# A change to a kernel

A Trainium2 kernel in raw Bass. Each change is traced through the code before it is run; then its result is given, and at the end why.

## The inputs

From the reference program:

~~~python
kernel_name = 'mk_gnn_resnorm_d4_gnn_r32_5e09a2'
~~~

The reference program's inputs, by name, type and shape:

~~~text
x: float32 [3125, 128]
src: int32 [50000]
dst: int32 [50000]
edge_attr_128: float32 [50000, 128]
L0_gnn_u: float32 [1, 64]
L0_gnn_W1a: float32 [256, 256]
L0_gnn_b1a: float32 [256]
L0_gnn_W1b: float32 [256, 256]
L0_gnn_b1b: float32 [256]
L0_gnn_W2a: float32 [384, 256]
L0_gnn_b2a: float32 [256]
L0_gnn_W2b: float32 [256, 128]
L0_gnn_b2b: float32 [128]
L1_gnn_W1: float32 [128, 128]
L1_gnn_att_src1: float32 [4, 32]
L1_gnn_att_dst1: float32 [4, 32]
L1_gnn_b1: float32 [128]
L1_gnn_W2: float32 [128, 128]
L1_gnn_att_src2: float32 [1, 128]
L1_gnn_att_dst2: float32 [1, 128]
L1_gnn_b2: float32 [128]
L2_gnn_Ws0: float32 [128, 256]
L2_gnn_Wn0: float32 [128, 256]
L2_gnn_b0: float32 [256]
L2_gnn_Ws1: float32 [256, 256]
L2_gnn_Wn1: float32 [256, 256]
L2_gnn_b1: float32 [256]
L2_gnn_Ws2: float32 [256, 128]
L2_gnn_Wn2: float32 [256, 128]
L2_gnn_b2: float32 [128]
L3_gnn_mlp_w: float32 [128, 128]
L3_gnn_mlp_b: float32 [128]
L3_gnn_scale: float32 [128]
~~~

## The kernel

This version passes the check below. Parts that the changes do not touch are left out, as marked.

~~~python
from contextlib import ExitStack
import concourse.bass as bass
from concourse import mybir
F32 = mybir.dt.float32
BF16 = mybir.dt.bfloat16
I32 = mybir.dt.int32
ALU = mybir.AluOpType
ACT = mybir.ActivationFunctionType
AX_X = mybir.AxisListType.X
P = 128
N_NODES, N_EDGES, D = 3125, 50000, 128
NB = -(-N_EDGES // P)
NT = 26
NODES = NT * P
S = NB + NT - 1
# ... lines 16 to 19 left out
CH = 98
NCH = 4
BCH = S // 4
# ... lines 23 to 27 left out
HEADS = 4
assert NG % (2 * PAIRS) == 0 and NG % UNROLL == 0 and UNROLL % 2 == 0 and S % (2 * G) == 0 and NCH * CH >= NB and NCOL * COLS == NODES and S <= 512 and NT * P > N_NODES + 1
WEIGHTS = {"W1a": (2, 256), "W1bT": (2, 256), "W2a": (3, 256), "W2b": (2, 128), "gW1": (1, 128), "gW2": (1, 128),
# ... lines 31 to 38 stand in the diff
        out[name] = at
        at += n
    return out, at
W_AT, W_COLS = offsets({k: c * n for k, (c, n) in WEIGHTS.items()})
B_AT, B_COLS = offsets(BIAS_ROWS)
R_AT, R_COLS = offsets(SPREAD_ROWS)
PASSES = ["mlp", "gat1", "gat2", "sage0", "sage1", "sage2", "pool"]
# ... lines 46 to 55 stand in the diff
TABLE_PARTS = 4
NPACK = -(-NT // 4)
TERMS = (384, 448)
def fills_read(upto, who):
    return sum(f[2] == who for f in FILLS[:upto])
def packs(per):
    return [list(range(a, min(a + per, NT))) for a in range(0, NT, per)]
def program(nc, edges_i, ea_blocks, x_rows, xT_in, wpack, bpack, rpack, out):
    with ExitStack() as ctx:
        def sb(name, shape, dt=F32):
            return ctx.enter_context(nc.sbuf_tensor(name, shape, dt))
        def sem(name):
            return ctx.enter_context(nc.semaphore(name))
        table = {k: nc.dram_tensor(f"table_{k}", (NODES, ROW[k]), F32, kind="Internal").ap() for k in PASSES}
        neg_rows = nc.dram_tensor("neg_rows", (S, P), BF16, kind="Internal").ap()
        rel_rows = nc.dram_tensor("rel_rows", (S, P), BF16, kind="Internal").ap()
        ps = ctx.enter_context(nc.psum_tensor("ps", [P, 8, 512], F32))
        big = sb("big", [P, 5, NODES])
        x_sb = sb("x_sb", [P, NT, D])
        xT = sb("xT", [P, NODES])
        h_sb = sb("h_sb", [P, NT, D + 2 * HEADS])
        inv_T = sb("inv_T", [P, NODES])
        y_sb = sb("y_sb", [P, NT, D])
# ... lines 79 to 81 left out
        ident = sb("ident", [P, P])
        ones = sb("ones", [P, P])
# ... lines 84 to 87 left out
        src_idx = sb("src_idx", [P, S + 2 * G], I32)
# ... lines 89 to 93 left out
        Wc = sb("Wc", [P, 2, 256])
# ... lines 95 to 125 left out
        edges_f = part_of_big(2048, 2048).rearrange("p (k c e) -> p k c e", k=4, c=NCH)
        sel = part_of_big(4096, NCH * S).rearrange("p (c s) -> p c s", c=NCH)
        moved = part_of_big(5760, S)
# ... lines 129 to 137 left out
        moved_last = part_of_big(9160, S)
        row_b = part_of_big(8640, 4 * 2 * P // 2).bitcast(BF16).rearrange("p (q k e) -> p q k e", q=4, k=2)
        sum_T = big[:, 0:3, :]
        def sum_rows(k):
# ... lines 142 to 147 stand in the diff
        hidden = h_sb[:, :, :].rearrange("p t f -> p (t f)")[:, 0:8 * COLS].rearrange("p (k u n) -> p k u n", k=2, u=4)
        flags = y_sb[0:1, :, :].rearrange("p t f -> p (t f)")
        def neg_node(m):
# ... lines 151 to 153 left out
        def weight(name, c, m0=0, m=None):
            n = WEIGHTS[name][1]
            at = W_AT[name] + c * n + m0
            return w_sb[:, at:at + (n - m0 if m is None else m)]
        def bias_row(name, m0=0, m=None):
            at = B_AT[name] + m0
            return b_sb[0:1, at:at + (BIAS_ROWS[name] - m0 if m is None else m)]
        def spread(name):
            return r_sb[:, R_AT[name]:R_AT[name] + SPREAD_ROWS[name]]
        def over_tiles(row):
            return row.unsqueeze(1).to_broadcast([P, NT, D])
        def pick(t):
            return slice(t * P, (t + 1) * P)
        def pack_columns(u):
# ... lines 168 to 173 stand in the diff
        rows_ready_parts = sem("rows_ready_parts")
        terms_ready, leak_ready = sem("terms_ready"), sem("leak_ready")
        hp_ready, carry_ready, old_max_ready = sem("hp_ready"), sem("carry_ready"), sem("old_max_ready")
        sel_ready, cols_moved, rows_moved, tables_ready, rows_ready, rows_stored = (
            sem("sel_ready"), sem("cols_moved"), sem("rows_moved"), sem("tables_ready"), sem("rows_ready"),
            sem("rows_stored"))
        dve_link, act_link = sem("dve_link"), sem("act_link")
        fill_done, read_by = sem("fill_done"), {"act": sem("read_by_act"), "dve": sem("read_by_dve")}
        table_written = sem("table_written")
        acc_zeroed = sem("acc_zeroed")
# ... lines 184 to 191 left out
        x_ready = sem("x_ready")
        y_half, y_made, row_summed = sem("y_half"), sem("y_made"), sem("row_summed")
        squares_summed = sem("squares_summed")
# ... lines 195 to 200 stand in the diff
        out_written = sem("out_written")
        gathered = [sem("gathered0"), sem("gathered1")]
        wide_gathered = [sem(f"wide_gathered{q}") for q in range(4)]
        idx_staged, pool_tick = sem("idx_staged"), sem("pool_tick")
        onehot_ready, summed, accumulated = sem("onehot_ready"), sem("summed"), sem("accumulated")
        ea_loaded = [sem("ea_loaded0"), sem("ea_loaded1")]
# ... lines 207 to 250 left out
        block = ctx.enter_context(nc.Block())
        @block.sync
# ... lines 253 to 263 stand in the diff
                    lo, hi = (-(-len(units) * k // TABLE_PARTS) for k in (i, i + 1))
# ... lines 265 to 274 stand in the diff
                write_parts(table[k].rearrange("(t p) f -> p t f", p=P), rows_sb, per, ready)
            def load_ea(g, b, freed, at):
                if not early(g, 2):
                    sp.wait_ge(freed, at + g - 1)
                for j, blk in enumerate(step_values(mybir.EngineType.SP, block_i, g, NB - 1)):
                    sp.dma_start(ea_sb[:, b, j, :], ea_blocks[bass.ds(blk, 1), :, :].rearrange("o p e -> p (o e)"))\
                      .then_inc(ea_loaded[b], 16)
            def load_rows_of(rows_in_dram, to, loaded, g, b):
                sp.dma_start(to[:, b, :],
                             rows_in_dram[bass.ds(g * G, G), :].rearrange("s e -> (s e)").partition_broadcast(P))\
# ... lines 285 to 291 stand in the diff
                n, heads = SOFTMAX[k]
                sp.wait_ge(rows_stored, 128)
                sp.wait_ge(acc_zeroed, PASSES.index(k) + 1)
                def slot(s, b):
                    if has(s, 1):
                        if not early(s, 3):
                            sp.wait_ge(rise_ready, n * NG + s - 2)
                        load_rows_of(neg_rows, neg_b, neg_loaded, s - 1, 1 - b)
                    if has(s):
                        if not heads:
                            load_ea(s, b, taken, n * NG)
                        else:
                            if not early(s, 2):
                                sp.wait_ge(rel_ready, n * NG + s - 1)
# ... lines 306 to 318 left out
            for u, tiles in enumerate(packs(4)):
                sp.wait_ge(x_ready, 3 * NPACK + u + 1)
                at = slice(tiles[0], min(tiles[-1] + 1, full))
                if at.start < at.stop:
                    sp.dma_start(out_tiles[:, at, :], x_sb[:, at, :]).then_inc(out_written, 16)
            sp.dma_start(out[full * P:N_NODES, :], x_sb[0:N_NODES - full * P, full, :]).then_inc(out_written, 16)
            sp.wait_ge(out_written, 16 * (1 + -(-full // 4)))
        @block.gpsimd
# ... lines 327 to 333 stand in the diff
                first = base[k] // 2
                def stage(pair, to):
                    pool.tensor_copy(idx_stage[:, to, :], src_idx[:, bass.ds(pair * 2 * G, 2 * G)])\
# ... lines 337 to 369 left out
        def _(pe):
            pe.wait_ge(below_ready, 1)
            for c in range(NCH):
                mm = pe.matmul(ps[0:NT - 1, 0, 0:1], below[0:CH, c, 0:NT - 1], ones[0:CH, 0:1],
                               start=(c == 0), stop=(c == NCH - 1))
            mm.then_inc(keys_summed, 1)
# ... lines 376 to 398 stand in the diff
                    who = FILLS[n - RING][2]
                    pe.wait_ge(read_by[who], fills_read(n - RING + 1, who))
                return ps[:, n % RING, :]
            def row_products(name, per, width, terms, bias):
                for u, tiles in enumerate(packs(per)):
                    bank = fill(name, u)
                    for i, t in enumerate(tiles):
                        to = bank[:, i * width:(i + 1) * width]
                        for n, (act, w) in enumerate(terms):
                            mm = pe.matmul(to, act[:, pick(t)], w, start=(n == 0),
                                           stop=(n == len(terms) - 1 and bias is None))
                        if bias is not None:
                            mm = pe.matmul(to, ones[0:1, :], bias, start=False, stop=True)
                    mm.then_inc(fill_done, 1)
            def column_products(name, terms_of):
                for c in range(NCOL):
                    at = slice(c * COLS, (c + 1) * COLS)
                    for m in range(2):
                        bank = fill(name, 2 * c + m)
# ... lines 418 to 420 left out
                        mm.then_inc(fill_done, 1)
            def turn_rows(name, of, ready, before=0):
                for u, tiles in enumerate(packs(4)):
                    bank = fill(name, u)
                    pe.wait_ge(ready, before + u + 1)
                    for i, t in enumerate(tiles):
# ... lines 427 to 433 stand in the diff
                for k in range(2):
                    mm = pe.matmul(bank[:, 0:256], weight("W1bT", k, m * P, P), weight("W2a", 1 + k),
                                   start=(k == 0), stop=(k == 1))
                mm.then_inc(fill_done, 1)
            bank = fill("Wc", 2)
# ... lines 439 to 441 left out
            mm.then_inc(fill_done, 1)
            pe.wait_ge(att_built, 1)
            pe.matmul(fill("att", 0)[:, 0:2 * HEADS], weight("gW1T", 0), att_block[:, :], start=True, stop=True)\
# ... lines 445 to 451 stand in the diff
                        pe.wait_ge(pre_ready, g - 1)
                    pe.wait_ge(ea_loaded[b], 16 * G * (half(g, b) + 1))
                    for j in range(G):
                        mm = pe.matmul(ps[:, 2 * b + j // 2, (j % 2) * 256:(j % 2) * 256 + 256], ea_sb[:, b, j, :],
                                       weight("W1a", 1), start=True, stop=True)
                    mm.then_inc(edge_product, 1)
                if has(g, 3):
# ... lines 459 to 461 left out
                    for j in range(G):
                        if has(g, 4):
                            pe.wait_ge(accumulated, G * (g - 4) + j + 1)
# ... lines 465 to 471 stand in the diff
            for m in range(2):
                for u, tiles in enumerate(packs(4)):
                    bank = fill("mT", 7 * m + u)
                    for i, t in enumerate(tiles):
                        mm = pe.transpose(bank[:, i * P:(i + 1) * P], mean[:, t, m * P:(m + 1) * P], ident[:, :])
                    mm.then_inc(fill_done, 1)
            for u, tiles in enumerate(packs(4)):
                bank = fill("flag", u)
                for i, t in enumerate(tiles):
                    mm = pe.transpose(bank[0:1, i * P:(i + 1) * P], mean[:, t, 2 * P:2 * P + 1], ident[:, :])
                mm.then_inc(fill_done, 1)
            pe.wait_ge(read_by["act"], fills_read(FIRST_FILL["hid0"], "act"))
# ... lines 484 to 491 left out
            pe.wait_ge(read_by["act"], fills_read(FIRST_FILL["h1"], "act"))
            row_products("h1", 3, D + 2 * HEADS, [(xT, gcat["gat1"][:, :])], None)
            for u, tiles in enumerate(packs(4)):
                bank = fill("invT", u)
# ... lines 496 to 498 left out
                mm.then_inc(fill_done, 1)
            def softmax_pass(k):
# ... lines 501 to 505 left out
                def take(x, b):
# ... lines 507 to 511 left out
                    for j in range(G):
                        if heads:
                            mm = pe.transpose(ps[:, 2 + b, j * P:(j + 1) * P], rows[:, b, j, 0:D], ident[:, :])
                        else:
                            to = ps[:, b, j * P:(j + 1) * P]
# ... lines 517 to 544 left out
                def wait_for_maxima(x):
                    pe.wait_ge(max_ready, at + x + 1)
                    pe.wait_ge(dst_terms_ready, min(at + x + 3, at + NG) if isinstance(x, int) else at + x + 3)
# ... lines 548 to 593 left out
            pe.wait_ge(read_by["act"], fills_read(FIRST_FILL["gT"], "act"))
            softmax_pass("gat1")
            turn_rows("gT", lambda t: y_sb[:, t, :], g1_ready)
            pe.wait_ge(read_by["act"], fills_read(FIRST_FILL["h2"], "act"))
            row_products("h2", 3, D + 2, [(big[:, 3, :], gcat["gat2"][:, :])], None)
            pe.wait_ge(read_by["act"], fills_read(FIRST_FILL["x2T"], "act"))
            softmax_pass("gat2")
            turn_rows("x2T", lambda t: x_sb[:, t, :], x_ready, NPACK)
            def sum_pass(k, by_row):
# ... lines 603 to 606 left out
                def slot(g, q):
# ... lines 608 to 615 left out
                    for j in range(G):
                        to = ps[:, 4 + 2 * b + j // 2, (j % 2) * 256:(j % 2) * 256 + 256]
# ... lines 618 to 627 left out
            pe.wait_ge(read_by["act"], fills_read(FIRST_FILL["sh0"], "act"))
            column_products("sh0", lambda m: [(weight("Ws0", 0, m * P, P), xT),
                                              (weight("Wn0", 0, m * P, P), sum_T[:, 0, :])])
            pe.wait_ge(read_by["act"], fills_read(FIRST_FILL["p1"], "act"))
# ... lines 632 to 634 left out
            column_products("sh1", lambda m: [(weight("Ws1", 0, m * P, P), big[:, 3, :]),
                                              (weight("Ws1", 1, m * P, P), big[:, 4, :]),
                                              (ident[:, :], sum_T[:, m, :])])
            pe.wait_ge(read_by["act"], fills_read(FIRST_FILL["p2"], "act"))
            row_products("p2", 4, D, [(big[:, 0, :], weight("Wn2", 0)), (big[:, 1, :], weight("Wn2", 1))], None)
# ... lines 640 to 650 stand in the diff
            def link(ins):
                links[0] += 1
                ins.then_inc(act_link, 1)
                act.wait_ge(act_link, links[0])
# ... lines 655 to 660 stand in the diff
                act.wait_ge(fill_done, n + 1)
                return ps[:, n % RING, :]
            def copy_rows(name, per, width, to, func=ACT.Copy):
                for u, tiles in enumerate(packs(per)):
                    bank = filled(name, u)[:, 0:len(tiles) * width].rearrange("p (t f) -> p t f", f=width)
                    act.activation(to[:, tiles[0]:tiles[-1] + 1, 0:width], bank, func).then_inc(read_by["act"], 1)
            def copy_turned(name, to):
                for u, tiles in enumerate(packs(4)):
                    bank = filled(name, u)
                    act.activation(to[:, tiles[0] * P:(tiles[-1] + 1) * P], bank[:, 0:len(tiles) * P], ACT.Copy)\
# ... lines 671 to 677 stand in the diff
                for j in range(G):
                    ins = act.activation(onehot[:, b, j, :], iota[:, 0:P], ACT.Square,
                                         bias=values[:, bass.ds(x * G + j, 1)], scale=-1.0)
                ins.then_inc(squares_ready, 1)
            def mark_edges(nth, x, b):
# ... lines 683 to 689 stand in the diff
                    act.wait_ge(elu_ready, g - 1)
                act.activation(neg_part[:, b], pre[:, b], ACT.Relu, scale=-1.0).then_inc(parts_ready, 1)
                if not early(g, 2):
                    act.wait_ge(summed, g - 1)
                act.activation(pos_part[:, b, :, 0:256], pre[:, b], ACT.Relu).then_inc(parts_ready, 1)
                act.wait_ge(parts_ready, 3 * g + 2)
                act.activation(neg_part[:, b], neg_part[:, b], ACT.Exp, scale=-1.0).then_inc(parts_ready, 1)
            slots(act, mlp_slot, 0)
            for m in range(2):
                for u, tiles in enumerate(packs(4)):
                    act.activation(big[:, 3 + m, tiles[0] * P:(tiles[-1] + 1) * P],
                                   filled("mT", 7 * m + u)[:, 0:len(tiles) * P], ACT.Copy)\
                       .then_inc(read_by["act"], 1)
            for u, tiles in enumerate(packs(4)):
                act.activation(flags[:, tiles[0] * P:(tiles[-1] + 1) * P],
                               filled("flag", u)[0:1, 0:len(tiles) * P], ACT.Copy).then_inc(read_by["act"], 1)
            low_bias = small[:, 0, 0:2]
            link(act.mul(low_bias, weight("b2a", 0), -1.0))
            def low_exp(u):
                act.wait_ge(hid0_parts, 2 * u + 1)
                act.activation(neg_node(u % 4), neg_node(u % 4), ACT.Exp, scale=-1.0).then_inc(hid0_parts, 1)
            for c in range(NCOL):
                for m in range(2):
                    u = 2 * c + m
                    bank = filled("hid0", u)
                    if u >= 4:
                        act.wait_ge(hid0_ready, u - 3)
                    act.activation(neg_node(u % 4), bank[:, 0:COLS], ACT.Relu, bias=low_bias[:, m:m + 1],
                                   scale=-1.0).then_inc(hid0_parts, 1)
                    act.activation(pos_node(u % 4), bank[:, 0:COLS], ACT.Relu, bias=weight("b2a", 0)[:, m:m + 1])\
                       .then_inc(read_by["act"], 1)
                    low_exp(u)
            def norm(n):
                for u in range(NPACK):
                    act.wait_ge(centered, (n - 1) * NPACK + u + 1)
                    at = pack_columns(u)
                    act.activation(spare[:, at], y_flat[:, at], ACT.Square).then_inc(squared, 1)
                act.wait_ge(var_ready, n)
                act.activation(stat[:, 1, :], stat[:, 2, :], ACT.Sqrt).then_inc(rooted, 1)
# ... lines 729 to 732 left out
            def softmax_pass(k):
# ... lines 734 to 753 left out
                def exponentials(x, b):
# ... lines 755 to 757 left out
                    act.activation(gaps[:, b, 0, :], rise[:, b, :], ACT.Relu).then_inc(gaps_split, 1)
                    act.activation(gaps[:, b, 1, :], rise[:, b, :], ACT.Relu, scale=-1.0).then_inc(gaps_split, 1)
                    act.wait_ge(gaps_split, 2 * (at + x + 1))
                    act.activation(gaps[:, b], gaps[:, b], ACT.Exp, scale=-1.0).then_inc(exp_ready, 1)
# ... lines 762 to 778 left out
            for step in range(NPACK + 1):
                if step < NPACK:
                    at = pack_columns(step)
                    act.wait_ge(attended, step + 1)
                    act.activation(spare[:, at], y_flat[:, at], ACT.Relu, scale=-1.0).then_inc(negative_ready, 1)
                if step:
                    at = pack_columns(step - 1)
                    act.wait_ge(negative_ready, step)
                    act.activation(spare[:, at], spare[:, at], ACT.Exp, scale=-1.0).then_inc(g_low, 1)
# ... lines 788 to 792 left out
            def relu_columns(name, bias, to):
                for c in range(NCOL):
                    for m in range(2):
                        bank = filled(name, 2 * c + m)
                        act.activation(big[:, to + m, c * COLS:(c + 1) * COLS], bank[:, 0:COLS], ACT.Relu,
                                       bias=weight(bias, 0)[:, m:m + 1]).then_inc(read_by["act"], 1)
            relu_columns("sh0", "sb0", 3)
            copy_rows("p1", 2, 256, low)
            relu_columns("sh1", "sb1", 0)
# ... lines 802 to 809 stand in the diff
            links = [0]
            def link(ins):
                links[0] += 1
                ins.then_inc(dve_link, 1)
                dve.wait_ge(dve_link, links[0])
# ... lines 815 to 831 left out
            dve.tensor_copy(tile_i[:, :], ps[0:1, 1, 0:S])
            dve.tensor_scalar(tile_f[:, :], ps[:, 1, 0:S], float(P), None, ALU.mult)
            link(dve.tensor_tensor(block_f[:, :], iota[:, :], ps[:, 1, 0:S], ALU.subtract))
            dve.tensor_copy(block_i[:, :], block_f[0:1, :])
# ... lines 836 to 844 stand in the diff
            link(dve.scalar_tensor_tensor(last_rel[:, :], dst_rel[:, :], 1.0, last_f[:, :], ALU.add, ALU.mult))
            link(dve.tensor_scalar(last_rel[:, :], last_rel[:, :], -1.0, None, ALU.add))
            dve.drain().then_inc(tables_ready, 1)
            for q in range(4):
                dve.wait_ge(rows_moved, q + 1)
                bank = ps[0:BCH, 5 + q % 2, :]
                link(dve.tensor_scalar(tile_col[0:BCH, q:q + 1], bank[:, 2 * P:2 * P + 1], float(P), None, ALU.mult))
                link(dve.tensor_copy(row_f[0:BCH, q, 0, :], bank[:, P:2 * P]))
                link(dve.tensor_tensor(row_f[0:BCH, q, 0, :], bank[:, 0:P], row_f[0:BCH, q, 0, :], ALU.not_equal))
                dve.tensor_scalar(row_b[0:BCH, q, 0, :], row_f[0:BCH, q, 0, :], NEG, None, ALU.mult)
                ins = dve.tensor_scalar(row_b[0:BCH, q, 1, :], bank[:, 0:P], tile_col[0:BCH, q:q + 1], None,
                                        ALU.subtract)
# ... lines 857 to 867 stand in the diff
                                  weight("att1", 0, i, 1), None, ALU.mult).then_inc(terms_built, 1)
            dve.wait_ge(terms_built, 2)
            dve.sem_inc(att_built, 1)
            for m in range(2):
                dve.tensor_copy(Wc[:, m, :], filled("Wc", m)[:, 0:256]).then_inc(read_by["dve"], 1)
            dve.tensor_copy(bc[:, :], filled("Wc", 2)[0:1, 0:256]).then_inc(read_by["dve"], 1)
            dve.tensor_copy(gcat["gat1"][:, D:D + 2 * HEADS], filled("att", 0)[:, 0:2 * HEADS])\
               .then_inc(read_by["dve"], 1)
            dve.tensor_copy(gcat["gat2"][:, D:D + 2], filled("att", 1)[:, 0:2]).then_inc(read_by["dve"], 1)
            dve.tensor_copy(gcat["gat1"][:, 0:D], weight("gW1", 0))
            link(dve.tensor_copy(gcat["gat2"][:, 0:D], weight("gW2", 0)))
            def zero(k, what):
                dve.memset(what, 0.0).then_inc(acc_zeroed, 1)
                dve.wait_ge(acc_zeroed, PASSES.index(k) + 1)
# ... lines 882 to 885 left out
            def adding(k, g, tiles, bank_of, acc):
                def add(j):
                    to = acc(tiles[j])
# ... lines 889 to 891 left out
                    dve.tensor_tensor(to, to, bank_of(j), ALU.add).then_inc(accumulated, 1)
                return add
            def accumulate(k, g, tiles, bank_of, acc):
                add = adding(k, g, tiles, bank_of, acc)
                for j in range(G):
# ... lines 897 to 906 stand in the diff
                                 lambda t: mean[:, bass.ds(t, 1), :])
                for j in range(G):
# ... lines 909 to 933 left out
            link(dve.tensor_tensor(mean, mean, inv_row[:, :].unsqueeze(2).to_broadcast([P, NT, SUMS["mlp"]]),
                                   ALU.mult))
            dve.sem_inc(mean_ready, 1)
            for c in range(NCOL):
                for m in range(2):
                    u = 2 * c + m
                    dve.wait_ge(hid0_parts, 2 * (u + 1))
                    dve.wait_ge(read_by["act"], fills_read(FIRST_FILL["hid0"] + u + 1, "act"))
# ... lines 942 to 946 left out
            def of_pack(u):
                return slice(packs(4)[u][0], packs(4)[u][-1] + 1)
            def bank_rows(name, u):
                return filled(name, u)[:, 0:len(packs(4)[u]) * D].rearrange("p (t f) -> p t f", f=D)
            def pause(u):
# ... lines 952 to 957 left out
            def norm(n, *makers):
                first = (n - 1) * NPACK
                def sum_rows_of(u):
                    dve.wait_ge(y_made, first + u + 1)
                    dve.tensor_reduce(stat[:, 0, of_pack(u)], y_sb[:, of_pack(u), :], AX_X, ALU.add)\
                       .then_inc(row_summed, 1)
                def center(u):
                    dve.wait_ge(row_summed, first + u + 1)
                    dve.scalar_tensor_tensor(y_sb[:, of_pack(u), :], per_node(stat[:, 0, of_pack(u)]), 1.0 / D,
                                             y_sb[:, of_pack(u), :], ALU.mult, ALU.subtract).then_inc(centered, 1)
                def sum_squares(u):
                    dve.wait_ge(squared, first + u + 1)
                    dve.tensor_reduce(stat[:, 2, of_pack(u)], spare.rearrange("p (t f) -> p t f", t=NT)[:, of_pack(u), :],
                                      AX_X, ALU.add).then_inc(squares_summed, 1)
                in_packs(*makers, sum_rows_of, center, pause, sum_squares)
                dve.wait_ge(squares_summed, first + NPACK)
                dve.tensor_scalar(stat[:, 2, :], stat[:, 2, :], 1.0 / D, EPS, ALU.mult, ALU.add).then_inc(var_ready, 1)
                dve.wait_ge(rooted, n)
                link(dve.reciprocal(stat[:, 0, :], stat[:, 1, :]))
                for u in range(NPACK):
                    dve.scalar_tensor_tensor(x_sb[:, of_pack(u), :], y_sb[:, of_pack(u), :], -1.0,
                                             per_node(stat[:, 0, of_pack(u)]), ALU.mult, ALU.mult).then_inc(x_ready, 1)
                dve.wait_ge(x_ready, first + NPACK)
            def join_mlp(u):
                dve.tensor_tensor(y_sb[:, of_pack(u), :], bank_rows("out0", u), x_sb[:, of_pack(u), :], ALU.add)\
                   .then_inc(read_by["dve"], 1)
# ... lines 984 to 989 stand in the diff
                left = small[:, 0, 0:NT * heads].rearrange("p (t h) -> p t h", t=NT)
                part3 = small[:, 1, 0:NT * heads].rearrange("p (t h) -> p t h", t=NT)
# ... lines 992 to 998 left out
            def softmax_pass(k):
                n, heads = SOFTMAX[k]
                at, all_at, width = n * NG, base[k], SUMS[k]
                acc = sum_rows(k)
# ... lines 1003 to 1013 left out
                def weigh(x, b):
# ... lines 1015 to 1018 left out
                    dve.tensor_tensor(hp[:, b, :], value, gaps[:, b, 1, :], ALU.mult).then_inc(hp_ready, 1)
# ... lines 1020 to 1024 left out
                def run_products(x, b):
                    dve.wait_ge(hp_ready, at + x + 1)
                    dve.tensor_tensor_scan(w_run[:, b, :], gaps[:, b, 0, :], hp[:, b, :], w_run[:, 1 - b, G * P - 1:G * P],
                                           ALU.mult, ALU.add).then_inc(run_ready, 1)
# ... lines 1029 to 1150 left out
            dve.wait_ge(read_by["act"], fills_read(FIRST_FILL["invT"], "act"))
# ... lines 1152 to 1156 left out
            def join_elu(u):
                dve.wait_ge(positive_ready, u + 1)
                dve.scalar_tensor_tensor(y_sb[:, of_pack(u), :],
                                         spare.rearrange("p (t f) -> p t f", t=NT)[:, of_pack(u), :], -1.0,
                                         y_sb[:, of_pack(u), :], ALU.add, ALU.add).then_inc(g1_ready, 1)
            in_packs(*attention_output("gat1", softmax_pass("gat1"), "gb1"), pause, pause, positive_side, join_elu)
            dve.wait_ge(read_by["act"], fills_read(FIRST_FILL["x2T"], "act"))
            split_terms("gat2")
            def join_attention(u):
                dve.wait_ge(attended, NPACK + u + 1)
# ... lines 1167 to 1193 left out
            dve.tensor_tensor(big[:, 0, :], big[:, 0, :], inv_T[:, :], ALU.mult).then_inc(agg_scaled, 1)
# ... lines 1195 to 1199 left out
            dve.wait_ge(read_by["act"], fills_read(FIRST_FILL["out2"], "act"))
            sum_pass("sage2", True)
            by_node = sum_rows("sage2")
            def scale_sums(u):
                dve.tensor_tensor(by_node[:, of_pack(u), :], by_node[:, of_pack(u), :],
                                  per_node(inv_row[:, of_pack(u)]), ALU.mult).then_inc(sums_scaled, 1)
            def join_sage(u):
                dve.wait_ge(sums_scaled, u + 1)
                dve.tensor_tensor(y_sb[:, of_pack(u), :], bank_rows("out2", u), by_node[:, of_pack(u), :], ALU.add)\
                   .then_inc(read_by["dve"], 1)
            def add_residual(u):
                dve.wait_ge(read_by["dve"], fills_read(FIRST_FILL["out2"] + u + 1, "dve"))
                dve.scalar_tensor_tensor(y_sb[:, of_pack(u), :], y_sb[:, of_pack(u), :], 0.0, x_sb[:, of_pack(u), :],
# ... lines 1213 to 1225 stand in the diff
                dve.wait_ge(y_half, u + 1)
# ... lines 1227 to 1233 stand in the diff
    n = NCH * CH * P
    src = np.zeros(n, np.int32)
    src[:N_EDGES] = a["src"]
# ... lines 1237 to 1245 left out
    x_rows = np.zeros((NODES, D), np.float32)
    x_rows[:N_NODES] = a["x"]
    def head_last(w, axis):
        shape = list(w.shape)
        if w.shape == (HEADS, D // HEADS):
            return w.T
        cut_shape = shape[:axis] + [HEADS, D // HEADS] + shape[axis + 1:]
        return np.swapaxes(w.reshape(cut_shape), axis, axis + 1).reshape(shape)
# ... lines 1254 to 1259 left out
 "Ws0": a["L2_gnn_Ws0"], "Wn0": a["L2_gnn_Wn0"],
               "Ws1": a["L2_gnn_Ws1"], "Wn1": a["L2_gnn_Wn1"], "Ws2": a["L2_gnn_Ws2"], "Wn2": a["L2_gnn_Wn2"],
               "mlpT": a["L3_gnn_mlp_w"].T, "b2a": a["L0_gnn_b2a"].reshape(2, P).T,
               "sb0": a["L2_gnn_b0"].reshape(2, P).T, "sb1": a["L2_gnn_b1"].reshape(2, P).T}
# ... lines 1264 to 1272 stand in the diff
        "bpack": np.concatenate([bias[k].reshape(-1) for k in BIAS_ROWS]).reshape(1, -1),
        "rpack": np.concatenate([spread[k].reshape(-1) for k in SPREAD_ROWS]).reshape(1, -1),
# ... lines 1275 to 1288 left out
~~~

## The check

Each version is built for the chip and then run in the instruction-level simulator with its race detector on. The run must end, and the outputs must be finite and agree with the reference within bounds. A version can fail by a data race, a semaphore race, a deadlock, NaN or inf, wrong values, a read of memory that it has not written, or a refusal by the build. The simulator fills memory that was never written with NaN and refuses most reads of bytes that still belong to an earlier tile.

## Change 1, to the kernel above

~~~diff
--- before.py
+++ after.py
@@ -31,8 +31,8 @@
            "gW1T": (1, 128), "gW2T": (1, 128), "att1": (1, 2), "att2": (1, 2), "b1b": (1, 2),
            "Ws0": (1, 256), "Wn0": (1, 256), "Ws1": (2, 256), "Wn1": (2, 256), "Ws2": (2, 128), "Wn2": (2, 128),
            "mlpT": (1, 128), "b2a": (1, 2), "sb0": (1, 2), "sb1": (1, 2)}
-BIAS_ROWS = {"b1a": 256, "b2b": 128, "sb2": 128, "mlp_b": 128}
-SPREAD_ROWS = {"gb1": 128, "gb2": 128, "scale": 128}
+BIAS_ROWS = {"b2b": 128, "sb2": 128, "mlp_b": 128}
+SPREAD_ROWS = {"b1a": 256, "gb1": 128, "gb2": 128, "scale": 128}
 def offsets(sizes):
     at, out = 0, {}
     for name, n in sizes.items():
@@ -46,10 +46,10 @@
 ROW = {"mlp": 256, "gat1": D + HEADS, "gat2": D + 1, "sage0": 128, "sage1": 256, "sage2": 128, "pool": 128}
 SUMS = {"mlp": 2 * P + 1, "gat1": D + 2 * HEADS, "gat2": D + 2, "sage0": P, "sage1": 2 * P, "sage2": P, "pool": 2 * D}
 SOFTMAX = {"gat1": (0, HEADS), "gat2": (1, 1), "pool": (2, 0)}
-STAGES = [("Wc", 3, "dve"), ("att", 2, "dve"), ("tab0", 13, "act"), ("mT", 14, "act"), ("flag", 7, "act"),
+STAGES = [("tab0", 13, "dve"), ("Wc", 3, "dve"), ("att", 2, "dve"), ("mT", 14, "act"), ("flag", 7, "act"),
           ("hid0", 16, "act"), ("out0", 7, "dve"), ("x1T", 7, "act"), ("h1", 9, "act"), ("invT", 7, "act"),
           ("gT", 7, "act"), ("h2", 9, "act"), ("x2T", 7, "act"), ("sh0", 16, "act"), ("p1", 13, "act"),
-          ("sh1", 16, "act"), ("p2", 7, "act"), ("out2", 7, "dve"), ("aT", 7, "act"), ("mo", 7, "act")]
+          ("sh1", 16, "act"), ("p2", 7, "act"), ("out2", 7, "dve"), ("last", 14, "act")]
 FILLS = [(name, u, who) for name, n, who in STAGES for u in range(n)]
 FIRST_FILL = {name: [f[0] for f in FILLS].index(name) for name, _, _ in STAGES}
 RING = 4
@@ -142,6 +142,7 @@
             at = lo if k == "sage2" else 0
             return part_of_big(at, NT * SUMS[k]).rearrange("p (t f) -> p t f", t=NT)
         spare = big[:, 2, :]
+        big_rows = big[:, 3:5, :].rearrange("p a n -> p (a n)").rearrange("p (t f) -> p t f", t=NT)
         y_flat = y_sb[:, :, :].rearrange("p t f -> p (t f)")
         turned = y_flat[:, 0:2048].rearrange("p (b g f) -> p b g f", b=2, g=G)
         hp = y_flat[:, 2048:3072].rearrange("p (b n) -> p b n", b=2)
@@ -168,6 +169,7 @@
             tiles = packs(4)[u]
             return slice(tiles[0] * D, (tiles[-1] + 1) * D)
         edges_loaded, weights_loaded, x_loaded = sem("edges_loaded"), sem("weights_loaded"), sem("x_loaded")
+        x_rows_loaded, src_ready = sem("x_rows_loaded"), sem("src_ready")
         iotas_ready, consts_ready = sem("iotas_ready"), sem("consts_ready")
         below_ready, keys_summed, moved_ready, tiles_spread = (
             sem("below_ready"), sem("keys_summed"), sem("moved_ready"), sem("tiles_spread"))
@@ -195,6 +197,7 @@
         sums_scaled = sem("sums_scaled")
         edges_weighed, loops_weighed, loops_added, attended = (
             sem("edges_weighed"), sem("loops_weighed"), sem("loops_added"), sem("attended"))
+        totals_bounded, totals_inverted = sem("totals_bounded"), sem("totals_inverted")
         negative_ready, positive_ready = sem("negative_ready"), sem("positive_ready")
         agg_scaled = sem("agg_scaled")
         agg3_ready = sem("agg3_ready")
@@ -253,11 +256,6 @@
         def _(sp):
             sp.dma_start(edges_in[0:CH, :], edges_i).then_inc(edges_loaded, 16)
             sp.dma_start(xT[:, :], xT_in).then_inc(x_loaded, 16)
-            sp.dma_start(x_sb[:, :, :], x_rows.rearrange("(t p) f -> p t f", p=P)).then_inc(x_loaded, 16)
-            sp.wait_ge(rows_ready, 1)
-            for q in range(4):
-                sp.dma_start(neg_rows[q * BCH:(q + 1) * BCH, :], row_b[0:BCH, q, 0, :]).then_inc(rows_stored, 16)
-                sp.dma_start(rel_rows[q * BCH:(q + 1) * BCH, :], row_b[0:BCH, q, 1, :]).then_inc(rows_stored, 16)
             def write_parts(to, rows_sb, per, ready):
                 units = packs(per)
                 for i in range(TABLE_PARTS):
@@ -265,10 +263,10 @@
                     tiles = slice(units[lo][0], units[hi - 1][-1] + 1)
                     sp.wait_ge(*ready(hi - 1))
                     sp.dma_start(to[:, tiles, :], rows_sb[:, tiles, :]).then_inc(table_written, 16)
-            def write_table(k, rows_sb, stage=None, per=4, norms=0):
+            def write_table(k, rows_sb, stage=None, per=4, norms=0, who="act"):
                 if stage:
                     def ready(u):
-                        return read_by["act"], fills_read(FIRST_FILL[stage] + u + 1, "act")
+                        return read_by[who], fills_read(FIRST_FILL[stage] + u + 1, who)
                 else:
                     def ready(u):
                         return x_ready, (norms - 1) * NPACK + u + 1
@@ -285,7 +283,11 @@
                   .then_inc(loaded[b], 16)
             wide = big[:, 3:5, :].rearrange("p a n -> p (a n)").rearrange("p (t f) -> p t f", t=NT)
             low = big[:, 0:2, :].rearrange("p a n -> p (a n)").rearrange("p (t f) -> p t f", t=NT)
-            write_table("mlp", wide, "tab0", 2)
+            write_table("mlp", wide, "tab0", 2, who="dve")
+            sp.wait_ge(rows_ready, 1)
+            for q in range(4):
+                sp.dma_start(neg_rows[q * BCH:(q + 1) * BCH, :], row_b[0:BCH, q, 0, :]).then_inc(rows_stored, 16)
+                sp.dma_start(rel_rows[q * BCH:(q + 1) * BCH, :], row_b[0:BCH, q, 1, :]).then_inc(rows_stored, 16)
             sp.wait_ge(tables_ready, 1)
             slots(sp, lambda g, b: load_ea(g, b, edge_product, 0), 0)
             def softmax_rows(k):
@@ -327,7 +329,7 @@
         def _(pool):
             pool.iota(iota_i[:, :], pattern=[[1, S]], base=0, channel_multiplier=0).then_inc(iotas_ready, 1)
             pool.iota(part_i[:, :], pattern=[[0, 1]], base=0, channel_multiplier=1).then_inc(iotas_ready, 1)
-            pool.wait_ge(tables_ready, 1)
+            pool.wait_ge(src_ready, 1)
             def gather_pass(k, *freed):
                 to, loaded = row_buffers(k)
                 n = len(to)
@@ -376,23 +378,6 @@
             pe.wait_ge(moved_ready, 1)
             pe.matmul(ps[:, 1, 0:S], ones[0:NT - 1, :], moved[0:NT - 1, :], start=True, stop=True)\
               .then_inc(tiles_spread, 1)
-            pe.wait_ge(sel_ready, 1)
-            for n, k in enumerate((0, 1, 3)):
-                for c in range(NCH):
-                    mm = pe.matmul(ps[:, 2 + n, 0:S], edges_f[0:CH, k, c, :], sel[0:CH, c, :],
-                                   start=(c == 0), stop=(c == NCH - 1))
-                mm.then_inc(cols_moved, 1)
-            for q in range(4):
-                at = slice(q * BCH, (q + 1) * BCH)
-                for n, k in enumerate((1, 2)):
-                    for c in range(NCH):
-                        pe.matmul(ps[0:BCH, 5 + q % 2, n * P:(n + 1) * P], sel[0:CH, c, at], edges_f[0:CH, k, c, :],
-                                  start=(c == 0), stop=(c == NCH - 1))
-                mm = pe.matmul(ps[0:BCH, 5 + q % 2, 2 * P:2 * P + 1], moved[0:NT - 1, at], ones[0:NT - 1, 0:1],
-                               start=True, stop=True)
-                mm.then_inc(rows_moved, 1)
-                if 1 <= q < 3:
-                    pe.wait_ge(rows_ready_parts, q)
             def fill(name, u):
                 n = FIRST_FILL[name] + u
                 if n >= RING:
@@ -427,7 +412,26 @@
                         mm = pe.transpose(bank[:, i * P:(i + 1) * P], of(t), ident[:, :])
                     mm.then_inc(fill_done, 1)
             pe.wait_ge(weights_loaded, 48)
-            pe.wait_ge(x_loaded, 32)
+            pe.wait_ge(x_loaded, 16)
+            pe.wait_ge(sel_ready, 1)
+            row_products("tab0", 2, 256, [(xT, weight("W1a", 0))], None)
+            pe.wait_ge(read_by["dve"], fills_read(FIRST_FILL["Wc"], "dve"))
+            for n, k in enumerate((0, 1, 3)):
+                for c in range(NCH):
+                    mm = pe.matmul(ps[:, 2 + n, 0:S], edges_f[0:CH, k, c, :], sel[0:CH, c, :],
+                                   start=(c == 0), stop=(c == NCH - 1))
+                mm.then_inc(cols_moved, 1)
+            for q in range(4):
+                at = slice(q * BCH, (q + 1) * BCH)
+                for n, k in enumerate((1, 2)):
+                    for c in range(NCH):
+                        pe.matmul(ps[0:BCH, 5 + q % 2, n * P:(n + 1) * P], sel[0:CH, c, at], edges_f[0:CH, k, c, :],
+                                  start=(c == 0), stop=(c == NCH - 1))
+                mm = pe.matmul(ps[0:BCH, 5 + q % 2, 2 * P:2 * P + 1], moved[0:NT - 1, at], ones[0:NT - 1, 0:1],
+                               start=True, stop=True)
+                mm.then_inc(rows_moved, 1)
+                if 1 <= q < 3:
+                    pe.wait_ge(rows_ready_parts, q)
             pe.wait_ge(rows_ready, 1)
             for m in range(2):
                 bank = fill("Wc", m)
@@ -445,7 +449,6 @@
               .then_inc(fill_done, 1)
             pe.matmul(fill("att", 1)[:, 0:2], weight("gW2T", 0), weight("att2", 0), start=True, stop=True)\
               .then_inc(fill_done, 1)
-            row_products("tab0", 2, 256, [(xT, weight("W1a", 0))], bias_row("b1a"))
             def mlp_slot(g, b):
                 if has(g):
                     if not early(g, 2):
@@ -465,7 +468,7 @@
                         mm = pe.matmul(ps[:, 4 + j, 0:SUMS["mlp"]], onehot[:, q, j, :], pos_part[:, q, j, :],
                                        start=True, stop=True)
                     mm.then_inc(summed, 1)
-            pe.wait_ge(read_by["act"], fills_read(FIRST_FILL["mT"], "act"))
+            pe.wait_ge(read_by["dve"], fills_read(FIRST_FILL["mT"], "dve"))
             slots(pe, mlp_slot, 3, head=4)
             pe.wait_ge(mean_ready, 1)
             mean = sum_rows("mlp")
@@ -640,11 +643,21 @@
             sum_pass("sage2", True)
             row_products("out2", 4, D, [(big[:, 0, :], weight("Ws2", 0)), (big[:, 1, :], weight("Ws2", 1))],
                          bias_row("sb2"))
-            pe.wait_ge(read_by["dve"], fills_read(FIRST_FILL["aT"], "dve"))
+            pe.wait_ge(read_by["dve"], fills_read(FIRST_FILL["last"], "dve"))
             softmax_pass("pool")
-            turn_rows("aT", lambda t: y_sb[:, t, :], agg3_ready)
-            pe.wait_ge(read_by["act"], fills_read(FIRST_FILL["mo"], "act"))
-            row_products("mo", 4, D, [(xT, weight("mlpT", 0))], bias_row("mlp_b"))
+            for u, tiles in enumerate(packs(4)):
+                bank = fill("last", 2 * u)
+                pe.wait_ge(agg3_ready, u + 1)
+                for i, t in enumerate(tiles):
+                    mm = pe.transpose(bank[:, i * P:(i + 1) * P], y_sb[:, t, :], ident[:, :])
+                mm.then_inc(fill_done, 1)
+                bank = fill("last", 2 * u + 1)
+                pe.wait_ge(read_by["act"], fills_read(FIRST_FILL["last"] + 2 * u + 1, "act"))
+                for i, t in enumerate(tiles):
+                    to = bank[:, i * D:(i + 1) * D]
+                    pe.matmul(to, xT[:, pick(t)], weight("mlpT", 0), start=True, stop=False)
+                    mm = pe.matmul(to, ones[0:1, :], bias_row("mlp_b"), start=False, stop=True)
+                mm.then_inc(fill_done, 1)
         @block.scalar
         def _(act):
             links = [0]
@@ -655,6 +668,7 @@
             act.dma_start(w_sb[:, :], wpack).then_inc(weights_loaded, 16)
             act.dma_start(b_sb[:, :], bpack).then_inc(weights_loaded, 16)
             act.dma_start(r_sb[:, :], rpack.rearrange("o n -> (o n)").partition_broadcast(P)).then_inc(weights_loaded, 16)
+            act.dma_start(x_sb[:, :, :], x_rows.rearrange("(t p) f -> p t f", p=P)).then_inc(x_rows_loaded, 16)
             fills = [0]
             def filled(name, u):
                 n = FIRST_FILL[name] + u
@@ -671,7 +685,6 @@
                        .then_inc(read_by["act"], 1)
             low = big[:, 0:2, :].rearrange("p a n -> p (a n)").rearrange("p (t f) -> p t f", t=NT)
             wide = big[:, 3:5, :].rearrange("p a n -> p (a n)").rearrange("p (t f) -> p t f", t=NT)
-            copy_rows("tab0", 2, 256, wide)
             def square_distances(k, x, b, values):
                 if not early(x, 2):
                     act.wait_ge(summed, base[k] + x - 1)
@@ -683,7 +696,10 @@
                 act.wait_ge(squares_ready, nth * NG + x + 1)
                 act.activation(onehot[:, b], onehot[:, b], ACT.Relu, bias=ones[:, 0:1], scale=-1.0)\
                    .then_inc(onehot_ready, 1)
-            act.wait_ge(tables_ready, 1)
+            act.wait_ge(rows_stored, 128)
+            mean = sum_rows("mlp")
+            zeros = ones[:, 0:1].unsqueeze(2).to_broadcast([P, NT, SUMS["mlp"]])
+            act.activation(mean, zeros, ACT.Copy, scale=0.0).then_inc(acc_zeroed, 1)
             def mlp_slot(g, b):
                 act.wait_ge(pre_ready, g + 1)
                 if not early(g, 2):
@@ -802,8 +818,11 @@
             copy_rows("p2", 4, D, h_sb)
             norm(3)
             softmax_pass("pool")
-            copy_turned("aT", xT)
-            copy_rows("mo", 4, D, y_sb, ACT.Relu)
+            for u, tiles in enumerate(packs(4)):
+                at = pack_columns(u)
+                act.activation(xT[:, at], filled("last", 2 * u)[:, 0:len(tiles) * P], ACT.Copy).then_inc(read_by["act"], 1)
+                act.activation(y_flat[:, at], filled("last", 2 * u + 1)[:, 0:len(tiles) * D], ACT.Relu)\
+                   .then_inc(read_by["act"], 1)
             norm(4)
         @block.vector
         def _(dve):
@@ -836,9 +855,20 @@
             for c in range(NCH):
                 ins = dve.tensor_scalar(sel[0:CH, c, :], block_f[0:CH, :], chunk_part[0:CH, c:c + 1], None, ALU.is_equal)
             ins.then_inc(sel_ready, 1)
+            link(dve.memset(src_idx[:, :], 0))
+            def filled(name, u):
+                n = FIRST_FILL[name] + u
+                dve.wait_ge(fill_done, n + 1)
+                return ps[:, n % RING, :]
+            dve.wait_ge(weights_loaded, 48)
+            for u, tiles in enumerate(packs(2)):
+                dve.tensor_tensor(big_rows[:, tiles[0]:tiles[-1] + 1, :],
+                                  filled("tab0", u).rearrange("p (t f) -> p t f", t=2)[:, 0:len(tiles), :],
+                                  spread("b1a").unsqueeze(1).to_broadcast([P, len(tiles), 256]), ALU.add)\
+                   .then_inc(read_by["dve"], 1)
+            dve.wait_ge(cols_moved, 1)
+            dve.tensor_copy(src_idx[:, 0:S], ps[:, 2, 0:S]).then_inc(src_ready, 1)
             dve.wait_ge(cols_moved, 3)
-            link(dve.memset(src_idx[:, :], 0))
-            dve.tensor_copy(src_idx[:, 0:S], ps[:, 2, 0:S])
             dve.tensor_tensor(dst_rel[:, :], ps[:, 3, 0:S], tile_f[:, :], ALU.subtract)
             link(dve.tensor_copy(moved_last, ps[:, 4, 0:S]))
             link(dve.tensor_tensor(last_f[:, :], ps[:, 3, 0:S], moved_last, ALU.not_equal))
@@ -857,11 +887,6 @@
                 ins.then_inc(rows_ready_parts, 1)
             dve.wait_ge(rows_ready_parts, 4)
             dve.drain().then_inc(rows_ready, 1)
-            def filled(name, u):
-                n = FIRST_FILL[name] + u
-                dve.wait_ge(fill_done, n + 1)
-                return ps[:, n % RING, :]
-            dve.wait_ge(weights_loaded, 48)
             link(dve.tensor_reduce(head_mask[:, :], ident[:, :].rearrange("p (c h) -> p h c", h=HEADS), AX_X, ALU.add))
             for i in range(2):
                 dve.tensor_scalar(att_block[:, i * HEADS:(i + 1) * HEADS], head_mask[:, :],
@@ -897,10 +922,11 @@
                     add(j)
             dve.wait_ge(rows_stored, 128)
             mean = sum_rows("mlp")
-            zero("mlp", mean)
             dve.wait_ge(table_written, 16 * TABLE_PARTS)
             link(dve.memset(pos_part[:, :, :, 256:257], 1.0))
             def mlp_slot(g, b, tiles=None):
+                if isinstance(g, int) and g == 3:
+                    dve.wait_ge(acc_zeroed, 1)
                 if has(g, 3):
                     dve.wait_ge(summed, g - 2)
                     add = adding("mlp", g - 3, tiles, lambda j: ps[:, 4 + j, 0:SUMS["mlp"]].unsqueeze(1),
@@ -984,6 +1010,7 @@
             def wait_for_join(u):
                 dve.wait_ge(read_by["dve"], fills_read(FIRST_FILL["out0"] + u + 1, "dve"))
                 dve.sem_inc(y_made, 1)
+            dve.wait_ge(x_rows_loaded, 16)
             norm(1, join_mlp, wait_for_join)
             def split_terms(k):
                 n, heads = SOFTMAX[k]
@@ -1213,13 +1240,19 @@
                                          ALU.max, ALU.add).then_inc(y_made, 1)
             norm(3, scale_sums, join_sage, add_residual)
             acc = softmax_pass("pool")
-            link(dve.tensor_scalar(acc[:, :, D:2 * D], acc[:, :, D:2 * D], 1.0, None, ALU.max))
-            link(dve.reciprocal(acc[:, :, D:2 * D], acc[:, :, D:2 * D]))
-            for u in range(NPACK):
-                dve.tensor_tensor(y_sb[:, of_pack(u), :], acc[:, of_pack(u), 0:D], acc[:, of_pack(u), D:2 * D], ALU.mult)\
+            def totals(u):
+                return acc[:, of_pack(u), D:2 * D]
+            def bound_totals(u):
+                dve.tensor_scalar(totals(u), totals(u), 1.0, None, ALU.max).then_inc(totals_bounded, 1)
+            def invert_totals(u):
+                dve.wait_ge(totals_bounded, u + 1)
+                dve.reciprocal(totals(u), totals(u)).then_inc(totals_inverted, 1)
+            def divide(u):
+                dve.wait_ge(totals_inverted, u + 1)
+                dve.tensor_tensor(y_sb[:, of_pack(u), :], acc[:, of_pack(u), 0:D], totals(u), ALU.mult)\
                    .then_inc(agg3_ready, 1)
             def scale_output(u):
-                dve.wait_ge(read_by["act"], fills_read(FIRST_FILL["mo"] + u + 1, "act"))
+                dve.wait_ge(read_by["act"], fills_read(FIRST_FILL["last"] + 2 * u + 2, "act"))
                 row = spread("scale").unsqueeze(1).to_broadcast([P, len(packs(4)[u]), D])
                 dve.tensor_tensor(y_sb[:, of_pack(u), :], y_sb[:, of_pack(u), :], row, ALU.mult).then_inc(y_half, 1)
             def add_both_residuals(u):
@@ -1227,7 +1260,7 @@
                 dve.scalar_tensor_tensor(y_sb[:, of_pack(u), :], x_sb[:, of_pack(u), :], 2.0, y_sb[:, of_pack(u), :],
                                          ALU.mult, ALU.add).then_inc(y_made, 1)
             dve.wait_ge(table_written, 16 * 7 * TABLE_PARTS)
-            norm(4, scale_output, add_both_residuals)
+            norm(4, bound_totals, invert_totals, divide, pause, scale_output, add_both_residuals)
 def lay_out(inputs):
     import numpy as np
     a = {k: np.asarray(v) for k, v in inputs.items()}
@@ -1264,9 +1297,9 @@
     cols = []
     for name, (c, m) in WEIGHTS.items():
         cols.append(weights[name].reshape(c, P, m).transpose(1, 0, 2).reshape(P, c * m))
-    bias = {"b1a": a["L0_gnn_b1a"], "b2b": a["L0_gnn_b2b"], "sb2": a["L2_gnn_b2"],
+    bias = {"b2b": a["L0_gnn_b2b"], "sb2": a["L2_gnn_b2"],
             "mlp_b": a["L3_gnn_mlp_b"]}
-    spread = {"gb1": head_last(a["L1_gnn_b1"], 0), "gb2": a["L1_gnn_b2"], "scale": a["L3_gnn_scale"]}
+    spread = {"b1a": a["L0_gnn_b1a"], "gb1": head_last(a["L1_gnn_b1"], 0), "gb2": a["L1_gnn_b2"], "scale": a["L3_gnn_scale"]}
     return {
         "edges_i": edges_i, "ea_blocks": ea_blocks, "x_rows": x_rows, "xT_in": np.ascontiguousarray(x_rows.T),
         "wpack": np.ascontiguousarray(np.concatenate(cols, axis=1)),
~~~

### Trace

1. The diff, in order.
- `BIAS_ROWS`/`SPREAD_ROWS`: `b1a` (256 columns) moves from `b_sb` to `r_sb`.
- `STAGES`: `tab0` goes first and is read by DVE; `aT` and `mo` become `last` (14, act).
- `big_rows`: a view of `big[:, 3:5]`.
- Semaphores `x_rows_loaded`, `src_ready`, `totals_bounded`, `totals_inverted`.
- SP: the table store precedes the row stores; the `x_sb` load moves to the ACT queue.
- Pool waits `src_ready`, not `tables_ready`.
- PE: `tab0` precedes the column and row moves (banks 2-6); the tail interleaves transposes and products.
- ACT: no `tab0` copy; it zeroes `mean`; the tail is interleaved.
- DVE: `tab0` add, split `cols_moved` wait, no `zero("mlp")`, `x_rows_loaded` wait, pipelined tail.
- `lay_out`: matching dictionaries.

2. Space and layout of `b1a`. `b_sb` loses 256 fp32 columns and `r_sb` gains 256, so the growth cancels. `bias` and `spread` are concatenated in the order of the dictionaries that give the offsets. The third weight DMA spreads `rpack` over P. DVE waits `weights_loaded` 48 before reading `spread("b1a")`. The only printed `bias_row("b1a")` is removed. Closed.

3. Fill numbers. `tab0` is 0..12, `Wc` 13..15, `att` 16 and 17, `mT` from 18. Banks by `n % 4`: `tab0` ends in bank 0, `Wc` is in 1, 2, 3, `att` in 0, 1, and `mT` starts in 2. Every `fill` takes its reader from `FILLS[n - RING][2]`; fill 13 needs 10 DVE reads and fill 18 needs 15. DVE increments `read_by["dve"]` in the order 13, 3, 2. ACT counts start at `mT`. Printed waits go through `fills_read`, so they shift together.

4. Does `tab0` fill 0 or 1 overwrite the set-up results in banks 0 and 1? `tile_i`, `tile_f` and `block_f` read bank 1, then `sel` is made and its last instruction carries `sel_ready`. PE now has `pe.wait_ge(sel_ready, 1)` before `row_products("tab0", ...)`. The Trainium skill (TensorE page) gives VectorE a strict FIFO, and `block_f` is also linked. Bank 0's sums feed `moved`, which precedes `tiles_spread`. No printed read of bank 1 follows `sel_ready`. Closed.

5. The `tab0` exchange. PE runs fills 0..3 freely; fill 4 needs one DVE read, and fill 12 needs nine. DVE reads each fill's bank as `(t f)`, t=2, f=256, for all 13 pairs (26 tiles, no remainder), adds the broadcast row, and writes `big_rows`. 2*3328 = 26*256 = 6656, so the view is exact. One tensor input is in PSUM, which is legal. `tab0` is one matmul per tile with start and stop both set, since bias is None.

6. Does `big_rows` hit set-up data? It starts at 9984. `sel` is 4096..5760, `moved` 5760..6176, `row_b` 8640..9152, `moved_last` 9160..9576: all below. Some scratch declarations are left out, so their places are not settled here.

7. Banks 2-6 afterwards. PE waits `fills_read(FIRST_FILL["Wc"], "dve")` = 13, so banks 2 and 3 are free before the column moves. DVE takes bank 2 after `cols_moved` 1, then banks 3 and 4 after 3. `Wc` fills 14 and 15 reuse banks 2 and 3 only after PE waits `rows_ready`, which DVE's drain gives after those reads. The MLP slots wait for 18 DVE reads before using banks 0-3. Closed.

8. Circular wait in the head? DVE: `sel_ready`, 13 adds, `cols_moved`, `rows_moved`, `rows_ready`. PE follows the same order; its `rows_ready_parts` waits for q=1, 2 sit between row moves as before. SP waits for `read_by["dve"]` up to 13 (first part: 4), then `rows_ready`, and stores. ACT waits `rows_stored` 128 = 8*16. None of these needs a later one.

9. Pool's `src_ready`. `link(dve.memset(src_idx...))` completes first; the copy of S columns carries the increment. The padding columns were zeroed earlier, so every index has a writer. Pool may now gather before `rows_ready`; the table wait and the places of the row buffers are in left-out lines, so aliasing with set-up scratch cannot be tested. No printed overlap is found.

10. Zeroing on ACT. `zeros` is `[P,1,1]` broadcast to [P,26,257]; `mean` covers 0..6682 of `big`. The operand is a constant one scaled by 0.0, finite. The skill's ScalarE page gives `func(scale * in + bias)`, so it writes 0. `ones` was written before PE's key sums, which lead through `rows_ready` to `rows_stored`. `edges_f`, `sel` and `moved` in that range were consumed before `rows_ready`. The row stores read at 8640 and beyond.

11. Can DVE accumulate before that zeroing ends? The explicit wait is only at integer `g == 3`, and the DVE `slots` call is left out. If slot 3 were dynamic the line would be absent. Yet the first add waits `summed` 1; PE's first sum reads `pos_part`, whose columns 0:256 ACT writes after the zeroing in its own FIFO. PE's wait for `pos_part` lies in left-out lines, but the data dependence was there before. The later `zero` calls raise `acc_zeroed` to 2 and up on DVE after the MLP pass, so value 1 can only be ACT's.

12. `x_sb` and `xT`. PE waits `x_loaded` 16, now the sole `xT` load. `join_mlp` is the first printed reader of `x_sb`, behind `dve.wait_ge(x_rows_loaded, 16)`. Separate semaphores keep the counts unambiguous.

13. ACT lost its `tables_ready` wait. `rows_stored` implies `rows_ready`, which follows the `tables_ready` drain on DVE. The weights reach ACT's readers through the same chain, as DVE waited 48.

14. Tail on PE and ACT. For u=0 PE transposes after `agg3_ready` 1, ACT copies to `xT`, PE waits for the act count through fill 2u, then multiplies, and ACT writes Relu into `y_flat`. That overwrites pack u only after PE's transpose finished, by `fill_done`. At u=3, fill 6 waits for ACT's read of fill 2; at u=6, fill 13 waits for fill 9, and ACT reads in that order. `scale_output(u)` waits for `2u + 2`, which is Relu u. Counts 2 through 14 match.

15. DVE's pipelined tail. Do the ten stages of `in_packs` lock up with ACT, which squares nothing until all 14 `last` reads are done? The body of `in_packs` is left out; its `pause` arguments fit one step of lag per maker. Then `divide(6)` is at step 8 and `sum_squares(0)` at step 9, so every `agg3_ready` is issued before DVE first waits on `squared`. `scale_output(0)` at step 4 needs `divide(0)` from step 2. The bound, invert and divide steps each wait on the earlier pack's counter. `acc` ends at 6656, where `spare` begins, so ACT's squares cannot touch totals not yet divided.

16. Correction to step 11: the wait at `g == 3` need not carry the order alone; ACT's FIFO and the first sum's dependence do so as well.

17. Weighing. No printed line gives a fault. The residue is unseen placement: set-up scratch against `big_rows`, and gather buffers now filled earlier, which would be a data race. The riskiest new access is the `tab0` write of banks 0-1, closed by `pe.wait_ge(sel_ready, 1)`, with the tail's order closed by `divide(6)` preceding `sum_squares(0)`. The forecast is a pass.

Verdict before the run: it passes the check (chance of passing: 77 in 100).

### Result

The version passed the check.

## Why change 1 passed

A near version failed with a data race:

~~~text
PsumBankConflict: PSUM bank conflict (core 0): PE WRITE(ps) and the earlier DVE READ(ps) both use PSUM bank 0, partitions 0-31, and nothing orders them: the earlier instruction is DVE instruction #71 and engine PE is only synchronized with DVE instructions through #68.
Prior Instruction I-8803 : DVE TensorCopy wait:S[fill_done]>=17 out=[dt.float32@gcat1_set+128:[[136, 128], [1, 8]]] in=[dt.float32@ps_set:[[4096, 128], [1, 8]]]  update:S[read_by_dve]++1
[cut]
~~~

From that version to this one:

~~~diff
--- before.py
+++ after.py
@@ -469,5 +469,5 @@
                                        start=True, stop=True)
                     mm.then_inc(summed, 1)
-            pe.wait_ge(read_by["act"], fills_read(FIRST_FILL["mT"], "act"))
+            pe.wait_ge(read_by["dve"], fills_read(FIRST_FILL["mT"], "dve"))
             slots(pe, mlp_slot, 3, head=4)
             pe.wait_ge(mean_ready, 1)
~~~

The easiest place to break was the hand-over from the set-up fills to the MLP slots on TensorE. `mlp_slot` writes `ps[:, 2 * b + j // 2, ...]` without calling `fill`, so the ring's own waits do not guard banks 0 to 3. One explicit wait before `slots(pe, mlp_slot, 3, head=4)` must cover every fill still being read.

Before the change the last fills ahead of `mT` were `tab0`, read by ACT. The new `STAGES` puts `tab0`, `Wc` and `att` there, all read by DVE. No "act" fill then precedes `mT`, so `fills_read(FIRST_FILL["mT"], "act")` is 0 and waits for nothing. With "dve" it is 13 + 3 + 2 = 18.

The near version had the "act" line. Its message names a DVE TensorCopy waiting `fill_done` >= 17: fill 16, `att` 0, in bank 0, copied to `gcat1` at column 128. PE knew DVE only through #68. That fits: `fill("att", 1)` is fill 17 and waits for the 14th DVE read, and #71 is then the 17th. The PE write is likely the first `edge_product` matmul; the message does not name it.

The rule comes from the message and the Trainium skill: two engines on one PSUM bank and quadrant must be ordered, whatever the columns.

On a chip. No chip run of this version is shown, and a pass in the simulator leaves that open.

The trace in hindsight. The forecast was right. Step 7 decided it: "The MLP slots wait for 18 DVE reads before using banks 0-3", which recounts to 13 + 3 + 2. It did not say that the "act" count would be 0, and step 17 ranked a different access, banks 0 and 1 under `tab0`, as riskiest. One sentence of step 15 is false, "The bound, invert and divide steps each wait on the earlier pack's counter": `bound_totals` waits on nothing, and `invert_totals(u)` and `divide(u)` wait for `u + 1`, the count of the preceding step for the same pack. The order it argued for still holds.

Steps 6 and 9 left set-up scratch and gather buffers open because the declarations are left out; the pass settles these for the simulator. Step 15 guessed the body of `in_packs`, and step 11 relied on left-out lines for PE's wait on `pos_part`; the pass agrees with both.

To carry over. When fills in a shared PSUM ring are reordered or given a new reader engine, recompute each wait that counts one engine's reads, since a count over the old reader can fall to 0 and guard nothing. Look first at writers that use the banks without calling `fill`.
